# A change to a kernel

A Trainium2 kernel in Tile for eight cores. Each change is traced through the code before it is run; then its result is given, and at the end why.

## The inputs

From the reference program:

~~~python
kernel_name = 'mk_seq_postln_d1_jaxref_r4_711e97'
~~~

The reference program's inputs, by name, type and shape, before any split over the cores:

~~~text
L0_attn_x: bfloat16 [2, 2048, 256]
L0_attn_Wq: bfloat16 [256, 512]
L0_attn_Wk: bfloat16 [256, 512]
L0_attn_Wv: bfloat16 [256, 256]
L0_attn_Wo: bfloat16 [256, 256]
L0_attn_lambda_q1: bfloat16 [16]
L0_attn_lambda_k1: bfloat16 [16]
L0_attn_lambda_q2: bfloat16 [16]
L0_attn_lambda_k2: bfloat16 [16]
L0_attn_gamma: bfloat16 [256]
L0_attn_beta: bfloat16 [256]
L0_ffn_rn_g: bfloat16 [256]
L0_ffn_rn_b: bfloat16 [256]
L0_ffn_router_w: bfloat16 [8, 256]
L0_ffn_router_b: bfloat16 [8]
L0_ffn_ln_g: bfloat16 [8, 256]
L0_ffn_ln_b: bfloat16 [8, 256]
L0_ffn_w1: bfloat16 [8, 256, 1024]
L0_ffn_b1: bfloat16 [8, 1024]
L0_ffn_w2: bfloat16 [8, 1024, 256]
L0_ffn_b2: bfloat16 [8, 256]
~~~

## The kernel

This version passes the check below.

~~~python
import math
import numpy as np
import concourse.bass as bass
import concourse.tile as tile
from concourse import mybir
F32 = mybir.dt.float32
BF = mybir.dt.bfloat16
I32 = mybir.dt.int32
U32 = mybir.dt.uint32
ALU = mybir.AluOpType
ACT = mybir.ActivationFunctionType
AX = mybir.AxisListType
PSUM = bass.MemoryType.PSUM
N_CORES = 8
B, S, D, H, E, I = 2, 2048, 256, 16, 8, 1024
HD = 16
QN = 512
NB = 4
KT = 16
CH = 3
EPS = 1e-5
LAMBDA_INIT = 0.8 - 0.6 * math.exp(-0.3 * 11)
def input_shard_spec():
    return {"L0_attn_x": ("core_a", None, None)}
def kernel(tc: tile.TileContext, ins: dict, outs: list) -> None:
    nc = tc.nc
    x = ins["L0_attn_x"]
    out = outs[0]
    g = {k.replace("L0_attn_", "").replace("L0_ffn_", ""): v for k, v in ins.items()}
    mask_np = np.zeros((128, 2), np.float32)
    for p in range(128):
        mask_np[p, (p // 16) % 2] = 1.0
    mask_d = nc.inline_tensor(mask_np, name="mask_c")
    sel_np = np.zeros((E, E, 128), np.float32)
    for e in range(E):
        sel_np[e, e, :] = 1.0 / 256.0
    sel_d = nc.inline_tensor(sel_np, name="sel_c")
    iota_d = nc.inline_tensor(np.tile(np.arange(8, dtype=np.float32), (128, 1)), name="iota_c")
    from contextlib import ExitStack
    with ExitStack() as st:
        cp = st.enter_context(tc.tile_pool(name="const", bufs=1))
        wp = st.enter_context(tc.tile_pool(name="work", bufs=2))
        pp = st.enter_context(tc.tile_pool(name="probs", bufs=4))
        psb = st.enter_context(tc.tile_pool(name="psb", bufs=2, space=PSUM))
        psa = st.enter_context(tc.tile_pool(name="psa", bufs=1, space=PSUM))
        psm = st.enter_context(tc.tile_pool(name="psm", bufs=1, space=PSUM))
        def big(nm):
            return psb.tile([128, CH * 512], F32, name=nm, tag="big")
        def misc(shape, dt=F32, nm="misc"):
            return psm.tile(shape, dt, name=nm, tag="misc")
        pid = nc.sync.partition_id()
        xg = []
        for j in range(4):
            t = cp.tile([128, 4, D], BF, name=f"xg{j}")
            off = ((pid + j) % 4) * 512
            nc.sync.dma_start(out=t[:], in_=x[0, bass.ds(off, 512), :].rearrange("(t p) d -> p t d", p=128))
            xg.append(t)
        identf = cp.tile([128, 128], F32, name="identf")
        nc.gpsimd.memset(identf[:], 0.0)
        nc.gpsimd.affine_select(out=identf[:], in_=identf[:], pattern=[[-1, 128]], compare_op=ALU.not_equal, fill=1.0, base=0, channel_multiplier=1)
        ident = cp.tile([128, 128], BF, name="ident")
        nc.vector.tensor_copy(out=ident[:], in_=identf[:])
        V = [cp.tile([128, 4, H, HD + 1], BF, name=f"v{j}") for j in range(4)]
        for j in range(4):
            nc.gpsimd.memset(V[j][:], 1.0)
        ones = cp.tile([128, 128], BF, name="ones")
        nc.gpsimd.memset(ones[:], 1.0)
        nhalf = cp.tile([128, 2], F32, name="nhalf")
        nc.gpsimd.memset(nhalf[:], -0.5)
        econ = cp.tile([128, 1], F32, name="econ")
        nc.gpsimd.memset(econ[:], math.e)
        mask = cp.tile([128, 2], F32, name="mask")
        nc.scalar.dma_start(out=mask[:], in_=mask_d[:, :])
        def load_w(nm, cols, eng):
            t = cp.tile([128, 2, cols], BF, name="w_" + nm)
            eng.dma_start(out=t[:], in_=g[nm][:, :].rearrange("(k p) c -> p k c", p=128))
            return t
        wq = load_w("Wq", 512, nc.scalar)
        wk = load_w("Wk", 512, nc.scalar)
        wv = load_w("Wv", 256, nc.scalar)
        wo = load_w("Wo", 256, nc.gpsimd)
        lam_in = cp.tile([128, 4, HD], BF, name="lam_in")
        for i, nm in enumerate(["lambda_q1", "lambda_k1", "lambda_q2", "lambda_k2"]):
            nc.gpsimd.dma_start(out=lam_in[:, i, :], in_=g[nm][None, :].broadcast_to([128, HD]))
        gam = cp.tile([128, D], BF, name="gam")
        nc.gpsimd.dma_start(out=gam[:], in_=g["gamma"][None, :].broadcast_to([128, D]))
        bet = cp.tile([128, D], BF, name="bet")
        nc.gpsimd.dma_start(out=bet[:], in_=g["beta"][None, :].broadcast_to([128, D]))
        rb = cp.tile([128, E], BF, name="rb")
        nc.gpsimd.dma_start(out=rb[:], in_=g["router_b"][None, :].broadcast_to([128, E]))
        iota = cp.tile([128, 8], F32, name="iota")
        nc.gpsimd.dma_start(out=iota[:], in_=iota_d[:, :])
        prm = cp.tile([32, D], BF, name="prm")
        nc.gpsimd.memset(prm[:], 0.0)
        nc.gpsimd.dma_start(out=prm[0:8, :], in_=g["ln_g"][:, :])
        nc.gpsimd.dma_start(out=prm[8:16, :], in_=g["ln_b"][:, :])
        nc.gpsimd.dma_start(out=prm[16:24, :], in_=g["router_w"][:, :])
        nc.gpsimd.dma_start(out=prm[24:25, :], in_=g["rn_g"][None, :])
        nc.gpsimd.dma_start(out=prm[25:26, :], in_=g["rn_b"][None, :])
        b1 = cp.tile([E, I], BF, name="b1")
        nc.gpsimd.dma_start(out=b1[:], in_=g["b1"][:, :])
        sel = cp.tile([E, E, 128], BF, name="sel")
        nc.gpsimd.dma_start(out=sel[:], in_=sel_d[:, :, :])
        b2 = cp.tile([E, D], BF, name="b2")
        nc.gpsimd.dma_start(out=b2[:], in_=g["b2"][:, :])
        w1 = []
        w2 = []
        for e in range(E):
            t = cp.tile([128, 2, I], BF, name=f"w1_{e}")
            nc.sync.dma_start(out=t[:], in_=g["w1"][e].rearrange("(k p) c -> p k c", p=128))
            w1.append(t)
        for e in range(E):
            t = cp.tile([128, 8, D], BF, name=f"w2_{e}")
            nc.sync.dma_start(out=t[:], in_=g["w2"][e].rearrange("(i p) d -> p i d", p=128))
            w2.append(t)
        xT = [cp.tile([128, 2, 512], BF, name=f"xT{j}") for j in range(4)]
        KTt = [[cp.tile([128, 512], BF, name=f"kt{m}_{j}") for j in range(4)] for m in range(4)]
        QZ = [cp.tile([128, 2, QN], BF, name=f"qz{m}") for m in range(4)]
        def transpose_x(j, split=False):
            ps = misc([128, 2, 512], BF, "xt_ps")
            for t in range(4):
                for k in range(2):
                    nc.tensor.transpose(ps[:, k, t * 128:(t + 1) * 128], xg[j][:, t, k * 128:(k + 1) * 128], ident[:])
            nc.vector.tensor_copy(out=xT[j][:], in_=ps[:])
        def q_mm(ps, m, c0, c1):
            for k in range(2):
                nc.tensor.matmul(ps, lhsT=wq[:, k, m * 128:(m + 1) * 128], rhs=xT[0][:, k, c0:c1], start=(k == 0), stop=(k == 1))
        def q_proj(m, c0, c1, ps):
            q_mm(ps, m, c0, c1)
            for s in range(2):
                nc.vector.tensor_scalar(out=QZ[m][:, s, c0:c1], in0=ps, scalar1=mask[:, s:s + 1], scalar2=None, op0=ALU.mult)
        def k_proj(ps, m, j, eng=None):
            for k in range(2):
                nc.tensor.matmul(ps, lhsT=wk[:, k, m * 128:(m + 1) * 128], rhs=xT[j][:, k, :], start=(k == 0), stop=(k == 1))
            if eng is None:
                nc.vector.tensor_copy(out=KTt[m][j][:], in_=ps)
            else:
                nc.scalar.copy(out=KTt[m][j][:], in_=ps)
        def v_proj(ps, j, h, act=False):
            for t in range(2):
                for k in range(2):
                    nc.tensor.matmul(ps[:, t * 256:(t + 1) * 256], lhsT=xT[j][:, k, (2 * h + t) * 128:(2 * h + t + 1) * 128], rhs=wv[:, k, :],
                                     start=(k == 0 and t == 0), stop=(k == 1), skip_group_check=True)
            dst = V[j][:, 2 * h:2 * h + 2, :, 0:HD]
            src = ps.rearrange("p (t h d) -> p t h d", t=2, h=H)
            if act:
                nc.scalar.copy(out=dst, in_=src)
            else:
                nc.vector.tensor_copy(out=dst, in_=src)
        transpose_x(0)
        q_proj(0, 0, 128, psa.tile([128, 512], F32, name="acc")[:, 0:128])
        k_proj(big("k0_ps")[:, 0:512], 0, 0, eng="act")
        def startup_piece(ci, ps):
            if ci == 0:
                v_proj(ps, 0, 0)
                transpose_x(1)
            elif ci == 1:
                v_proj(ps, 0, 1)
            elif ci == 2:
                k_proj(ps, 0, 1)
                transpose_x(2)
            elif ci == 3:
                v_proj(ps, 1, 0)
            elif ci == 4:
                v_proj(ps, 1, 1)
            elif ci == 5:
                k_proj(ps, 0, 2)
                transpose_x(3)
            elif ci == 6:
                v_proj(ps, 2, 0)
            elif ci == 7:
                v_proj(ps, 2, 1)
            elif ci == 8:
                k_proj(ps, 0, 3)
            elif ci == 9:
                v_proj(ps, 3, 0)
            elif ci == 10:
                v_proj(ps, 3, 1)
            elif ci == 11:
                q_proj(0, 128, 512, ps[:, 0:384])
            elif ci == 12:
                q_proj(1, 0, 512, ps)
        prod = wp.tile([128, 2, HD], F32, name="lprod")
        lsum = wp.tile([128, 2], F32, name="lsum")
        nlam = cp.tile([128, 1], F32, name="nlam")
        lv = lam_in[:].rearrange("p (a b) d -> p a b d", a=2)
        nc.vector.tensor_tensor(out=prod[:], in0=lv[:, :, 0, :], in1=lv[:, :, 1, :], op=ALU.mult)
        nc.vector.tensor_reduce(out=lsum[:], in_=prod[:], axis=AX.X, op=ALU.add)
        nc.scalar.activation(out=lsum[:], in_=lsum[:], func=ACT.Exp)
        nc.vector.tensor_tensor(out=nlam[:], in0=lsum[:, 1:2], in1=lsum[:, 0:1], op=ALU.subtract)
        nc.vector.tensor_scalar(out=nlam[:], in0=nlam[:], scalar1=-LAMBDA_INIT, scalar2=None, op0=ALU.add)
        prmT = cp.tile([128, 2, 32], F32, name="prmT")
        dgb = cp.tile([128, 2, E], F32, name="dgb")
        rwT = cp.tile([128, 2, E], F32, name="rwT")
        rbias = cp.tile([128, E], F32, name="rbias")
        def prep_params():
            ps = misc([128, 2, 32], BF, "prm_ps")
            for k in range(2):
                nc.tensor.transpose(ps[:, k, :], prm[:, k * 128:(k + 1) * 128], ident[0:32, 0:32])
            nc.vector.tensor_copy(out=prmT[:], in_=ps[:])
            nc.vector.tensor_tensor(out=dgb[:], in0=prmT[:, :, 8:16], in1=prmT[:, :, 0:8], op=ALU.subtract)
            nc.vector.tensor_scalar(out=dgb[:], in0=dgb[:], scalar1=1.0 / 256.0, scalar2=None, op0=ALU.mult)
            for k in range(2):
                nc.vector.tensor_scalar(out=rwT[:, k, :], in0=prmT[:, k, 16:24], scalar1=prmT[:, k, 24:25], scalar2=None, op0=ALU.mult)
            ps = misc([128, E], F32, "rb_ps")
            for k in range(2):
                bb = wp.tile([128, 128], F32, name="rnb_b")
                nc.vector.tensor_scalar(out=bb[:], in0=ones[:], scalar1=prmT[:, k, 25:26], scalar2=None, op0=ALU.mult)
                nc.tensor.matmul(ps[:], lhsT=bb[:], rhs=prmT[:, k, 16:24], start=(k == 0), stop=(k == 1))
            nc.vector.tensor_tensor(out=rbias[:], in0=ps[:], in1=rb[:], op=ALU.add)
            for b in range(NB):
                nc.gpsimd.tensor_tensor(out=xb[:, b, :], in0=xg[0][:, b, :], in1=bet[:], op=ALU.add)
        xb = cp.tile([128, NB, D], F32, name="xb")
        def prep_w1(e, h):
            ps = misc([128, 512], F32, "beta_ps")
            for k in range(2):
                bb = wp.tile([128, 128], BF, name="dgb_b")
                nc.vector.tensor_scalar(out=bb[:], in0=ones[:], scalar1=dgb[:, k, e:e + 1], scalar2=None, op0=ALU.mult)
                nc.tensor.matmul(ps[:], lhsT=bb[:], rhs=w1[e][:, k, h * 512:(h + 1) * 512], start=(k == 0), stop=False)
            nc.tensor.matmul(ps[:], lhsT=sel[:, e, :], rhs=b1[:, h * 512:(h + 1) * 512], start=False, stop=True)
            for k in range(2):
                sl = w1[e][:, k, h * 512:(h + 1) * 512]
                nc.vector.scalar_tensor_tensor(out=sl, in0=sl, scalar=prmT[:, k, e:e + 1], in1=ps[:], op0=ALU.mult, op1=ALU.add)
        def rsqrt(v, n):
            y = wp.tile([128, n], F32, name=f"rs_o{n}")
            nc.gpsimd.tensor_tensor(out=y[:], in0=v, in1=nhalf[:, 0:n], op=ALU.pow)
            return y[:]
        def stats(src):
            s6 = wp.tile([128, 6], F32, name="bn6")
            mv = wp.tile([128, 2], F32, name="bn2")
            nc.vector.bn_stats(out=s6[:], in_=src)
            nc.vector.bn_aggr(out=mv[:], in_=s6[:])
            return mv
        asb = [cp.tile([128, D], BF, name=f"asb{b}") for b in range(NB)]
        def finalize(b, m, acc):
            av = acc[:, 0:136].rearrange("p (u c) -> p u c", u=8)
            rec = wp.tile([128, 4, 2], F32, name="rec")
            nc.vector.reciprocal(out=rec[:].rearrange("p a b -> p (a b)"), in_=av[:, :, HD])
            nc.vector.tensor_scalar(out=rec[:, :, 1], in0=rec[:, :, 1], scalar1=nlam[:, 0:1], scalar2=None, op0=ALU.mult)
            tmp = wp.tile([128, 4, 2, HD], F32, name="atmp")
            nc.vector.tensor_tensor(out=tmp[:].rearrange("p a b d -> p (a b) d"), in0=av[:, :, 0:HD],
                                    in1=rec[:].rearrange("p a b -> p (a b)").unsqueeze(2).broadcast_to([128, 8, HD]), op=ALU.mult)
            nc.vector.tensor_tensor(out=asb[b][:, m * 64:(m + 1) * 64].rearrange("p (a d) -> p a d", a=4),
                                    in0=tmp[:, :, 0, :], in1=tmp[:, :, 1, :], op=ALU.add)
        xnT = [cp.tile([128, 2, 128], BF, name=f"xnT{b}") for b in range(NB)]
        comb = [cp.tile([128, E], F32, name=f"comb{b}") for b in range(NB)]
        yac = [cp.tile([128, D], F32, name=f"yac{b}") for b in range(NB)]
        hG = [cp.tile([128, 64, 128], BF, name=f"hG{b}") for b in range(1)]
        yout = [cp.tile([128, D], BF, name=f"yout{b}") for b in range(NB)]
        every = [cp.tile([128, N_CORES, D], BF, name=f"every{b}") for b in range(NB)]
        def post(b):
            ps = misc([128, 2, 128], BF, "at_ps")
            for k in range(2):
                nc.tensor.transpose(ps[:, k, :], asb[b][:, k * 128:(k + 1) * 128], ident[:])
            aT = wp.tile([128, 2, 128], BF, name="aT")
            nc.vector.tensor_copy(out=aT[:], in_=ps[:])
            ps = misc([128, D], F32, "wo_ps")
            for k in range(2):
                nc.tensor.matmul(ps[:], lhsT=aT[:, k, :], rhs=wo[:, k, :], start=(k == 0), stop=(k == 1))
            mv = stats(ps[:])
            ve = wp.tile([128, 1], F32, name="ve")
            nc.vector.tensor_scalar(out=ve[:], in0=mv[:, 1:2], scalar1=EPS, scalar2=None, op0=ALU.add)
            r = rsqrt(ve[:], 1)
            t = wp.tile([128, D], F32, name="ln_t")
            nc.vector.scalar_tensor_tensor(out=t[:], in0=ps[:], scalar=mv[:, 0:1], in1=gam[:], op0=ALU.subtract, op1=ALU.mult)
            y = wp.tile([128, D], F32, name="ln_y")
            nc.vector.scalar_tensor_tensor(out=y[:], in0=t[:], scalar=r, in1=xb[:, b, :], op0=ALU.mult, op1=ALU.add)
            mv = stats(y[:])
            vv = wp.tile([128, 2], F32, name="vv")
            nc.vector.tensor_scalar(out=vv[:, 0:1], in0=mv[:, 1:2], scalar1=1.0 + EPS, scalar2=EPS * EPS, op0=ALU.mult, op1=ALU.add)
            nc.vector.tensor_scalar(out=vv[:, 1:2], in0=mv[:, 1:2], scalar1=EPS, scalar2=None, op0=ALU.add)
            r = rsqrt(vv[:], 2)
            xn = wp.tile([128, D], F32, name="xn")
            nc.vector.tensor_scalar(out=xn[:], in0=y[:], scalar1=mv[:, 0:1], scalar2=r[:, 0:1], op0=ALU.subtract, op1=ALU.mult)
            hid = wp.tile([128, D], F32, name="hid")
            nc.gpsimd.tensor_scalar(out=hid[:], in0=y[:], scalar1=mv[:, 0:1], scalar2=r[:, 1:2], op0=ALU.subtract, op1=ALU.mult)
            ps = misc([128, 2, 128], F32, "xn_ps")
            for k in range(2):
                nc.tensor.transpose(ps[:, k, :], xn[:, k * 128:(k + 1) * 128], identf[:])
            nc.vector.tensor_scalar(out=xnT[b][:], in0=ps[:], scalar1=1.0, scalar2=None, op0=ALU.add)
            xnf = wp.tile([128, 2, 128], F32, name="xnf")
            nc.vector.tensor_copy(out=xnf[:], in_=ps[:])
            ps = misc([128, E], F32, "lg_ps")
            for k in range(2):
                nc.tensor.matmul(ps[:], lhsT=xnf[:, k, :], rhs=rwT[:, k, :], start=(k == 0), stop=(k == 1))
            lg = wp.tile([128, E], F32, name="lg")
            nc.vector.tensor_tensor(out=lg[:], in0=ps[:], in1=rbias[:], op=ALU.add)
            mx = wp.tile([128, 8], F32, name="mx")
            nc.vector.max(out=mx[:], in_=lg[:])
            ix = wp.tile([128, 8], U32, name="ix")
            nc.vector.max_index(out=ix[:], in_max=mx[:], in_values=lg[:])
            ixf = wp.tile([128, 8], F32, name="ixf")
            nc.vector.tensor_copy(out=ixf[:], in_=ix[:])
            ww = wp.tile([128, 2], F32, name="ww")
            nc.vector.tensor_tensor(out=ww[:, 1:2], in0=mx[:, 1:2], in1=mx[:, 0:1], op=ALU.subtract)
            nc.gpsimd.tensor_tensor(out=ww[:, 1:2], in0=econ[:], in1=ww[:, 1:2], op=ALU.pow)
            nc.vector.tensor_scalar(out=ww[:, 0:1], in0=ww[:, 1:2], scalar1=1.0, scalar2=None, op0=ALU.add)
            nc.vector.reciprocal(out=ww[:, 0:1], in_=ww[:, 0:1])
            nc.vector.tensor_tensor(out=ww[:, 1:2], in0=ww[:, 1:2], in1=ww[:, 0:1], op=ALU.mult)
            c2 = wp.tile([128, 8], F32, name="c2")
            nc.vector.tensor_scalar(out=comb[b][:], in0=iota[:], scalar1=ixf[:, 0:1], scalar2=ww[:, 0:1], op0=ALU.is_equal, op1=ALU.mult)
            nc.vector.tensor_scalar(out=c2[:], in0=iota[:], scalar1=ixf[:, 1:2], scalar2=ww[:, 1:2], op0=ALU.is_equal, op1=ALU.mult)
            nc.vector.tensor_tensor(out=comb[b][:], in0=comb[b][:], in1=c2[:], op=ALU.add)
            cb = wp.tile([128, E], BF, name="cb")
            nc.vector.tensor_copy(out=cb[:], in_=comb[b][:])
            ps = misc([E, 128], BF, "ct_ps")
            nc.tensor.transpose(ps[:], cb[:], ident[:])
            cT = wp.tile([E, 128], BF, name="cT")
            nc.vector.tensor_copy(out=cT[:], in_=ps[:])
            ps = misc([128, D], F32, "b2_ps")
            nc.tensor.matmul(ps[:], lhsT=cT[:], rhs=b2[:], start=True, stop=True)
            nc.vector.tensor_tensor(out=yac[b][:], in0=ps[:], in1=hid[:], op=ALU.add)
        def ffn1_chunk(b, c0):
            G = hG[0]
            c1 = min(64, c0 + 4 * CH)
            ps = big("g1_ps")
            for c in range(c0, c1):
                e, i = divmod(c, 8)
                for k in range(2):
                    nc.tensor.matmul(ps[:, (c - c0) * 128:(c - c0 + 1) * 128], lhsT=w1[e][:, k, i * 128:(i + 1) * 128],
                                     rhs=xnT[b][:, k, :], start=(k == 0 and (c - c0) % 4 == 0), stop=(k == 1), skip_group_check=True)
            nc.scalar.activation(out=G[:, c0:c1, :].rearrange("p c t -> p (c t)"), in_=ps[:, 0:(c1 - c0) * 128], func=ACT.Gelu)
            return c1
        def ffn1(b):
            c = 0
            while c < 64:
                c = ffn1_chunk(b, c)
        g2ps = {}
        def ffn2(b, e, half, alt=False):
            G = hG[0]
            if half == 0:
                g2ps[b, e] = psa.tile([128, 512], F32, name="acc")[:, 0:D] if alt else misc([128, D], F32, "g2_ps")[:]
            ps = g2ps[b, e]
            for i in range(4 * half, 4 * half + 4):
                nc.tensor.matmul(ps, lhsT=G[:, e * 8 + i, :], rhs=w2[e][:, i, :], start=(i == 0), stop=(i == 7))
            if half == 1:
                nc.vector.scalar_tensor_tensor(out=yac[b][:], in0=ps, scalar=comb[b][:, e:e + 1], in1=yac[b][:], op0=ALU.mult, op1=ALU.add)
        from concourse.kernels.custom_comms.mesh import tile_mesh_allgather_device
        of = out[:, :, :].rearrange("n s d -> (n s) d").rearrange("(r b p) d -> p r b d", p=128, b=NB)
        def final(b):
            mv = stats(yac[b][:])
            ve = wp.tile([128, 1], F32, name="ve2")
            nc.vector.tensor_scalar(out=ve[:], in0=mv[:, 1:2], scalar1=EPS, scalar2=None, op0=ALU.add)
            r = rsqrt(ve[:], 1)
            nc.vector.tensor_scalar(out=yout[b][:], in0=yac[b][:], scalar1=mv[:, 0:1], scalar2=r, op0=ALU.subtract, op1=ALU.mult)
            tile_mesh_allgather_device(tc, every[b][:], yout[b][:], "R p f -> S p R f", replica_groups=[list(range(N_CORES))])
            nc.sync.dma_start(out=of[:, :, b, :], in_=every[b][:])
        banks = [(b, m, kp, hh) for b in range(NB) for m in range(4) for kp in range(KT // 2) for hh in range(4)]
        NST = 32
        chunks = [banks[i:i + 2] for i in range(0, NST, 2)] + [banks[i:i + CH] for i in range(NST, len(banks), CH)]
        accs = {}
        def qk(ci):
            ps = big("s_ps")
            for r in range(2):
                for j, (b, m, kp, hh) in enumerate(chunks[ci]):
                    kt = 2 * kp + r
                    rows = slice(32 * hh, 32 * hh + 32)
                    nc.tensor.matmul(ps[:, j * 512 + r * 256:j * 512 + r * 256 + 256],
                                     lhsT=KTt[m][kt // 4][rows, (kt % 4) * 128:(kt % 4 + 1) * 128],
                                     rhs=QZ[m][rows, :, b * 128:(b + 1) * 128], start=(r == 0), stop=True, skip_group_check=True)
            if ci * 2 < NST:
                startup_piece(ci, ps[:, 1024:1536])
            return ps
        def exp(ci, ps):
            n = len(chunks[ci]) * 512
            p = pp.tile([128, CH * 512], BF, name="p_sb")
            nc.scalar.activation(out=p[:, 0:n], in_=ps[:, 0:n], func=ACT.Exp, scale=0.25)
            return p
        def av(ci, p):
            for j, (b, m, kp, hh) in enumerate(chunks[ci]):
                if (b, m) not in accs:
                    accs[(b, m)] = psa.tile([128, 512], F32, name="acc")
                acc = accs[(b, m)]
                h = m * 4 + hh
                for r in range(2):
                    kt = 2 * kp + r
                    for s in range(2):
                        u = 2 * hh + s
                        o = j * 512 + r * 256 + s * 128
                        nc.tensor.matmul(acc[:, u * 17:(u + 1) * 17], lhsT=p[:, o:o + 128],
                                         rhs=V[kt // 4][:, kt % 4, h, :], start=(kt == 0 and u == 0), stop=(kt == KT - 1), skip_group_check=True)
                if kp == KT // 2 - 1 and hh == 3:
                    finalize(b, m, acc)
        work = {}
        def at(ci, fn, *a):
            work.setdefault(ci, []).append((fn, a))
        def k_late(m, j):
            k_proj(misc([128, 512], F32, "k_ps")[:], m, j)
        def q_late(m):
            q_proj(m, 0, 512, misc([128, 512], F32, "q_ps")[:])
        n0 = NST // 2
        gl = 32.0 / CH
        for j in range(4):
            at(9 + j, k_late, 1, j)
        for m in range(2, 4):
            base = n0 + int((m - 2) * gl)
            at(base + 1, q_late, m)
            for j in range(4):
                at(base + 2 + 2 * j, k_late, m, j)
        at(n0 + 10, prep_params)
        for e in range(E):
            for h in range(2):
                at(n0 + 18 + (e * 2 + h) * 3 // 2, prep_w1, e, h)
        for b in range(NB - 1):
            base = n0 + int(((b + 1) * 4 - 1) * gl) + 3
            at(base, post, b)
            at(base + 12, ffn1, b)
            for e in range(E):
                at(base + 14 + 2 * e, ffn2, b, e, 0)
                at(base + 15 + 2 * e, ffn2, b, e, 1)
            at(base + 16 + 2 * E, final, b)
        n = len(chunks)
        pend = []
        s_ps = qk(0)
        for ci in range(n):
            p = exp(ci, s_ps)
            if ci + 1 < n:
                s_ps = qk(ci + 1)
            pend.append((ci, p))
            if len(pend) > 1:
                av(*pend.pop(0))
            for fn, a in work.get(ci, []):
                fn(*a)
        for pr in pend:
            av(*pr)
        b = NB - 1
        post(b)
        c, done = 0, 0
        while c < 64:
            c = ffn1_chunk(b, c)
            while done < (c - 12) // 8 or (c == 64 and done < E):
                ffn2(b, done, 0, alt=done % 2 == 1)
                ffn2(b, done, 1)
                done += 1
        final(b)
~~~

## The check

Each version is built for the chip and then run in the instruction-level simulator with its race detector on. The run must end, and the outputs must be finite and agree with the reference within bounds. A version can fail by a data race, a semaphore race, a deadlock, NaN or inf, wrong values, a read of memory that it has not written, or a refusal by the build. The simulator fills memory that was never written with NaN and refuses most reads of bytes that still belong to an earlier tile. Tile gives a tile its slot at its first write; tiles of one tag take their slots in the order in which the code first writes them, while other ready work may be reordered; a deadlock over slots is found when the kernel is built.

## Change 1, to the kernel above

~~~diff
--- before.py
+++ after.py
@@ -35,6 +35,10 @@
     for e in range(E):
         sel_np[e, e, :] = 1.0 / 256.0
     sel_d = nc.inline_tensor(sel_np, name="sel_c")
+    ind_np = np.zeros((128, 8), np.float32)
+    for p in range(128):
+        ind_np[p, p // 16] = 1.0
+    ind_d = nc.inline_tensor(ind_np, name="ind_c")
     iota_d = nc.inline_tensor(np.tile(np.arange(8, dtype=np.float32), (128, 1)), name="iota_c")
     from contextlib import ExitStack
     with ExitStack() as st:
@@ -44,6 +48,9 @@
         psb = st.enter_context(tc.tile_pool(name="psb", bufs=2, space=PSUM))
         psa = st.enter_context(tc.tile_pool(name="psa", bufs=1, space=PSUM))
         psm = st.enter_context(tc.tile_pool(name="psm", bufs=1, space=PSUM))
+        early = ExitStack()
+        ep = early.enter_context(tc.tile_pool(name="early", bufs=1))
+        ew = early.enter_context(tc.tile_pool(name="earlyw", bufs=2))
         def big(nm):
             return psb.tile([128, CH * 512], F32, name=nm, tag="big")
         def misc(shape, dt=F32, nm="misc"):
@@ -51,7 +58,7 @@
         pid = nc.sync.partition_id()
         xg = []
         for j in range(4):
-            t = cp.tile([128, 4, D], BF, name=f"xg{j}")
+            t = ep.tile([128, 4, D], BF, name=f"xg{j}")
             off = ((pid + j) % 4) * 512
             nc.sync.dma_start(out=t[:], in_=x[0, bass.ds(off, 512), :].rearrange("(t p) d -> p t d", p=128))
             xg.append(t)
@@ -62,7 +69,7 @@
         nc.vector.tensor_copy(out=ident[:], in_=identf[:])
         V = [cp.tile([128, 4, H, HD + 1], BF, name=f"v{j}") for j in range(4)]
         for j in range(4):
-            nc.gpsimd.memset(V[j][:], 1.0)
+            nc.gpsimd.memset(V[j][:, :, :, HD:HD + 1], 1.0)
         ones = cp.tile([128, 128], BF, name="ones")
         nc.gpsimd.memset(ones[:], 1.0)
         nhalf = cp.tile([128, 2], F32, name="nhalf")
@@ -71,38 +78,40 @@
         nc.gpsimd.memset(econ[:], math.e)
         mask = cp.tile([128, 2], F32, name="mask")
         nc.scalar.dma_start(out=mask[:], in_=mask_d[:, :])
-        def load_w(nm, cols, eng):
-            t = cp.tile([128, 2, cols], BF, name="w_" + nm)
+        def load_w(nm, cols, eng, pool):
+            t = pool.tile([128, 2, cols], BF, name="w_" + nm)
             eng.dma_start(out=t[:], in_=g[nm][:, :].rearrange("(k p) c -> p k c", p=128))
             return t
-        wq = load_w("Wq", 512, nc.scalar)
-        wk = load_w("Wk", 512, nc.scalar)
-        wv = load_w("Wv", 256, nc.scalar)
-        wo = load_w("Wo", 256, nc.gpsimd)
+        wk = load_w("Wk", 512, nc.scalar, ep)
+        wq = load_w("Wq", 512, nc.scalar, ep)
+        wv = load_w("Wv", 256, nc.scalar, ep)
         lam_in = cp.tile([128, 4, HD], BF, name="lam_in")
         for i, nm in enumerate(["lambda_q1", "lambda_k1", "lambda_q2", "lambda_k2"]):
-            nc.gpsimd.dma_start(out=lam_in[:, i, :], in_=g[nm][None, :].broadcast_to([128, HD]))
-        gam = cp.tile([128, D], BF, name="gam")
-        nc.gpsimd.dma_start(out=gam[:], in_=g["gamma"][None, :].broadcast_to([128, D]))
+            nc.sync.dma_start(out=lam_in[:, i, :], in_=g[nm][None, :].broadcast_to([128, HD]))
+        ind = cp.tile([128, 8], BF, name="ind")
+        nc.gpsimd.dma_start(out=ind[:], in_=ind_d[:, :])
         bet = cp.tile([128, D], BF, name="bet")
-        nc.gpsimd.dma_start(out=bet[:], in_=g["beta"][None, :].broadcast_to([128, D]))
-        rb = cp.tile([128, E], BF, name="rb")
-        nc.gpsimd.dma_start(out=rb[:], in_=g["router_b"][None, :].broadcast_to([128, E]))
-        iota = cp.tile([128, 8], F32, name="iota")
-        nc.gpsimd.dma_start(out=iota[:], in_=iota_d[:, :])
+        nc.sync.dma_start(out=bet[:], in_=g["beta"][None, :].broadcast_to([128, D]))
         prm = cp.tile([32, D], BF, name="prm")
         nc.gpsimd.memset(prm[:], 0.0)
-        nc.gpsimd.dma_start(out=prm[0:8, :], in_=g["ln_g"][:, :])
-        nc.gpsimd.dma_start(out=prm[8:16, :], in_=g["ln_b"][:, :])
-        nc.gpsimd.dma_start(out=prm[16:24, :], in_=g["router_w"][:, :])
-        nc.gpsimd.dma_start(out=prm[24:25, :], in_=g["rn_g"][None, :])
-        nc.gpsimd.dma_start(out=prm[25:26, :], in_=g["rn_b"][None, :])
+        nc.sync.dma_start(out=prm[0:8, :], in_=g["ln_g"][:, :])
+        nc.sync.dma_start(out=prm[8:16, :], in_=g["ln_b"][:, :])
+        nc.sync.dma_start(out=prm[16:24, :], in_=g["router_w"][:, :])
+        nc.sync.dma_start(out=prm[24:25, :], in_=g["rn_g"][None, :])
+        nc.sync.dma_start(out=prm[25:26, :], in_=g["rn_b"][None, :])
+        gam = cp.tile([128, D], BF, name="gam")
+        nc.sync.dma_start(out=gam[:], in_=g["gamma"][None, :].broadcast_to([128, D]))
+        rb = cp.tile([128, E], BF, name="rb")
+        nc.sync.dma_start(out=rb[:], in_=g["router_b"][None, :].broadcast_to([128, E]))
+        wo = load_w("Wo", 256, nc.sync, cp)
+        iota = cp.tile([128, 8], F32, name="iota")
+        nc.sync.dma_start(out=iota[:], in_=iota_d[:, :])
         b1 = cp.tile([E, I], BF, name="b1")
-        nc.gpsimd.dma_start(out=b1[:], in_=g["b1"][:, :])
+        nc.sync.dma_start(out=b1[:], in_=g["b1"][:, :])
         sel = cp.tile([E, E, 128], BF, name="sel")
         nc.gpsimd.dma_start(out=sel[:], in_=sel_d[:, :, :])
         b2 = cp.tile([E, D], BF, name="b2")
-        nc.gpsimd.dma_start(out=b2[:], in_=g["b2"][:, :])
+        nc.sync.dma_start(out=b2[:], in_=g["b2"][:, :])
         w1 = []
         w2 = []
         for e in range(E):
@@ -113,7 +122,8 @@
             t = cp.tile([128, 8, D], BF, name=f"w2_{e}")
             nc.sync.dma_start(out=t[:], in_=g["w2"][e].rearrange("(i p) d -> p i d", p=128))
             w2.append(t)
-        xT = [cp.tile([128, 2, 512], BF, name=f"xT{j}") for j in range(4)]
+        xT = [ep.tile([128, 2, 512], BF, name=f"xT{j}") for j in range(4)]
+        xb = cp.tile([128, NB, D], F32, name="xb")
         KTt = [[cp.tile([128, 512], BF, name=f"kt{m}_{j}") for j in range(4)] for m in range(4)]
         QZ = [cp.tile([128, 2, QN], BF, name=f"qz{m}") for m in range(4)]
         def transpose_x(j, split=False):
@@ -147,9 +157,11 @@
                 nc.scalar.copy(out=dst, in_=src)
             else:
                 nc.vector.tensor_copy(out=dst, in_=src)
+        ET = mybir.EngineType
+        st.enter_context(tc.manual_schedule(engines={ET.PE, ET.Activation, ET.DVE}))
         transpose_x(0)
+        k_proj(big("k0_ps")[:, 0:512], 0, 0, eng="act")
         q_proj(0, 0, 128, psa.tile([128, 512], F32, name="acc")[:, 0:128])
-        k_proj(big("k0_ps")[:, 0:512], 0, 0, eng="act")
         def startup_piece(ci, ps):
             if ci == 0:
                 v_proj(ps, 0, 0)
@@ -180,15 +192,16 @@
                 q_proj(0, 128, 512, ps[:, 0:384])
             elif ci == 12:
                 q_proj(1, 0, 512, ps)
-        prod = wp.tile([128, 2, HD], F32, name="lprod")
-        lsum = wp.tile([128, 2], F32, name="lsum")
         nlam = cp.tile([128, 1], F32, name="nlam")
-        lv = lam_in[:].rearrange("p (a b) d -> p a b d", a=2)
-        nc.vector.tensor_tensor(out=prod[:], in0=lv[:, :, 0, :], in1=lv[:, :, 1, :], op=ALU.mult)
-        nc.vector.tensor_reduce(out=lsum[:], in_=prod[:], axis=AX.X, op=ALU.add)
-        nc.scalar.activation(out=lsum[:], in_=lsum[:], func=ACT.Exp)
-        nc.vector.tensor_tensor(out=nlam[:], in0=lsum[:, 1:2], in1=lsum[:, 0:1], op=ALU.subtract)
-        nc.vector.tensor_scalar(out=nlam[:], in0=nlam[:], scalar1=-LAMBDA_INIT, scalar2=None, op0=ALU.add)
+        def lam_fn():
+            prod = wp.tile([128, 2, HD], F32, name="lprod")
+            lsum = wp.tile([128, 2], F32, name="lsum")
+            lv = lam_in[:].rearrange("p (a b) d -> p a b d", a=2)
+            nc.vector.tensor_tensor(out=prod[:], in0=lv[:, :, 0, :], in1=lv[:, :, 1, :], op=ALU.mult)
+            nc.vector.tensor_reduce(out=lsum[:], in_=prod[:], axis=AX.X, op=ALU.add)
+            nc.scalar.activation(out=lsum[:], in_=lsum[:], func=ACT.Exp)
+            nc.vector.tensor_tensor(out=nlam[:], in0=lsum[:, 1:2], in1=lsum[:, 0:1], op=ALU.subtract)
+            nc.vector.tensor_scalar(out=nlam[:], in0=nlam[:], scalar1=-LAMBDA_INIT, scalar2=None, op0=ALU.add)
         prmT = cp.tile([128, 2, 32], F32, name="prmT")
         dgb = cp.tile([128, 2, E], F32, name="dgb")
         rwT = cp.tile([128, 2, E], F32, name="rwT")
@@ -210,7 +223,6 @@
             nc.vector.tensor_tensor(out=rbias[:], in0=ps[:], in1=rb[:], op=ALU.add)
             for b in range(NB):
                 nc.gpsimd.tensor_tensor(out=xb[:, b, :], in0=xg[0][:, b, :], in1=bet[:], op=ALU.add)
-        xb = cp.tile([128, NB, D], F32, name="xb")
         def prep_w1(e, h):
             ps = misc([128, 512], F32, "beta_ps")
             for k in range(2):
@@ -242,18 +254,95 @@
                                     in1=rec[:].rearrange("p a b -> p (a b)").unsqueeze(2).broadcast_to([128, 8, HD]), op=ALU.mult)
             nc.vector.tensor_tensor(out=asb[b][:, m * 64:(m + 1) * 64].rearrange("p (a d) -> p a d", a=4),
                                     in0=tmp[:, :, 0, :], in1=tmp[:, :, 1, :], op=ALU.add)
-        xnT = [cp.tile([128, 2, 128], BF, name=f"xnT{b}") for b in range(NB)]
+        GROUPS = [(0, 1), (2,), (3,)]
+        GOF = {0: (0, 0), 1: (0, 1), 2: (1, 0), 3: (2, 0)}
+        xnT = [cp.tile([128, 2, 128 * len(gr)], BF, name=f"xnT{i}") for i, gr in enumerate(GROUPS)]
         comb = [cp.tile([128, E], F32, name=f"comb{b}") for b in range(NB)]
         yac = [cp.tile([128, D], F32, name=f"yac{b}") for b in range(NB)]
-        hG = [cp.tile([128, 64, 128], BF, name=f"hG{b}") for b in range(1)]
         yout = [cp.tile([128, D], BF, name=f"yout{b}") for b in range(NB)]
-        every = [cp.tile([128, N_CORES, D], BF, name=f"every{b}") for b in range(NB)]
-        def post(b):
+        aslow = [cp.tile([128, D], BF, name=f"aslow{b}") for b in range(NB)]
+        for b in range(NB):
+            nc.gpsimd.memset(aslow[b][:], 0.0)
+        red = cp.tile([8, 4, 8], F32, name="red")
+        flag = cp.tile([128, 1], I32, name="flag")
+        LIM = (4.0 * 60.0) ** 2
+        def g_sq(m, j):
+            ps = misc([8, 512], F32, "sq_ps")
+            if j < 4:
+                sq = ew.tile([128, 512], BF, name="ksq")
+                nc.gpsimd.tensor_tensor(out=sq[:], in0=KTt[m][j][:], in1=KTt[m][j][:], op=ALU.mult)
+                nc.tensor.matmul(ps[:], lhsT=ind[:], rhs=sq[:], start=True, stop=True)
+            else:
+                for s in range(2):
+                    sq = ew.tile([128, 512], BF, name="ksq")
+                    nc.gpsimd.tensor_tensor(out=sq[:], in0=QZ[m][:, s, :], in1=QZ[m][:, s, :], op=ALU.mult)
+                    nc.tensor.matmul(ps[:], lhsT=ind[:], rhs=sq[:], start=(s == 0), stop=(s == 1))
+            nc.vector.tensor_reduce(out=red[:, m, j:j + 1], in_=ps[:], axis=AX.X, op=ALU.max)
+        def g_flag():
+            bd = wp.tile([8, 4], F32, name="g_bd")
+            nc.vector.tensor_reduce(out=bd[:], in_=red[:, :, 0:4], axis=AX.X, op=ALU.max)
+            nc.vector.tensor_tensor(out=bd[:], in0=bd[:], in1=red[:, :, 4], op=ALU.mult)
+            nc.vector.tensor_scalar(out=bd[:], in0=bd[:], scalar1=LIM, scalar2=None, op0=ALU.is_le)
+            ok = wp.tile([8, 1], F32, name="g_ok")
+            nc.vector.tensor_reduce(out=ok[:], in_=bd[:], axis=AX.X, op=ALU.min)
+            nc.vector.tensor_scalar(out=ok[:], in0=ok[:], scalar1=-1.0, scalar2=1.0, op0=ALU.mult, op1=ALU.add)
+            un = wp.tile([8, 128], BF, name="g_un")
+            nc.vector.tensor_scalar(out=un[:], in0=ones[0:8, :], scalar1=ok[:, 0:1], scalar2=None, op0=ALU.mult)
+            ps = misc([128, 1], F32, "fl_ps")
+            nc.tensor.matmul(ps[:], lhsT=un[:], rhs=ones[0:8, 0:1], start=True, stop=True)
+            nc.vector.tensor_copy(out=flag[:], in_=ps[:])
+        def slow_head(ps, pt, b, m, hh, s, t0):
+            rows = slice(32 * hh, 32 * hh + 32)
+            h = m * 4 + hh
+            qs = QZ[m][rows, s, b * 128:(b + 1) * 128]
+            mx = wp.tile([128, 4], F32, name="sl_mx")
+            for j in range(4):
+                nc.tensor.matmul(ps[:, 0:512], lhsT=qs, rhs=KTt[m][j][rows, :], start=True, stop=True)
+                nc.vector.tensor_reduce(out=mx[:, j:j + 1], in_=ps[:, 0:512], axis=AX.X, op=ALU.max)
+            nm = wp.tile([128, 1], F32, name="sl_nm")
+            nc.vector.tensor_reduce(out=nm[:], in_=mx[:], axis=AX.X, op=ALU.max)
+            nc.vector.tensor_scalar(out=nm[:], in0=nm[:], scalar1=-0.25, scalar2=None, op0=ALU.mult)
+            o = ps[:, 1024:1024 + HD + 1]
+            for j in range(4):
+                nc.tensor.matmul(ps[:, 0:512], lhsT=qs, rhs=KTt[m][j][rows, :], start=True, stop=True)
+                p = wp.tile([128, 512], BF, name="sl_p")
+                nc.scalar.activation(out=p[:], in_=ps[:, 0:512], func=ACT.Exp, scale=0.25, bias=nm[:, 0:1])
+                for t in range(4):
+                    nc.tensor.transpose(pt[:, t * 128:(t + 1) * 128], p[:, t * 128:(t + 1) * 128], ident[:])
+                pT = wp.tile([128, 512], BF, name="sl_pT")
+                nc.vector.tensor_copy(out=pT[:], in_=pt[:])
+                for t in range(4):
+                    nc.tensor.matmul(o, lhsT=pT[:, t * 128:(t + 1) * 128], rhs=V[j][:, t, h, :], start=(j == 0 and t == 0), stop=(j == 3 and t == 3))
+            r = wp.tile([128, 1], F32, name="sl_r")
+            nc.vector.reciprocal(out=r[:], in_=ps[:, 1024 + HD:1024 + HD + 1])
+            if s == 0:
+                nc.vector.tensor_scalar(out=t0[:], in0=ps[:, 1024:1024 + HD], scalar1=r[:, 0:1], scalar2=None, op0=ALU.mult)
+            else:
+                nc.vector.tensor_scalar(out=r[:], in0=r[:], scalar1=nlam[:, 0:1], scalar2=None, op0=ALU.mult)
+                nc.vector.scalar_tensor_tensor(out=aslow[b][:, h * HD:(h + 1) * HD], in0=ps[:, 1024:1024 + HD], scalar=r[:, 0:1], in1=t0[:],
+                                               op0=ALU.mult, op1=ALU.add)
+        def g_if():
+            fv = nc.values_load(flag[0:1, 0:1], engines=[ET.PE, ET.Activation, ET.DVE])
+            ps = big("sl_ps")
+            pt = misc([128, 512], BF, "sl_pt")
+            with tc.If(fv > 0):
+                for b in range(NB):
+                    for m in range(4):
+                        for hh in range(4):
+                            t0 = wp.tile([128, HD], F32, name="sl_t0")
+                            for s in range(2):
+                                slow_head(ps, pt, b, m, hh, s, t0)
+        T = {}
+        def p0(b):
+            nc.vector.copy_predicated(out=asb[b][:], mask=flag[:].broadcast_to([128, D]), data=aslow[b][:])
             ps = misc([128, 2, 128], BF, "at_ps")
             for k in range(2):
                 nc.tensor.transpose(ps[:, k, :], asb[b][:, k * 128:(k + 1) * 128], ident[:])
             aT = wp.tile([128, 2, 128], BF, name="aT")
             nc.vector.tensor_copy(out=aT[:], in_=ps[:])
+            T[b] = [aT]
+        def p1(b):
+            aT, = T[b]
             ps = misc([128, D], F32, "wo_ps")
             for k in range(2):
                 nc.tensor.matmul(ps[:], lhsT=aT[:, k, :], rhs=wo[:, k, :], start=(k == 0), stop=(k == 1))
@@ -274,12 +363,19 @@
             nc.vector.tensor_scalar(out=xn[:], in0=y[:], scalar1=mv[:, 0:1], scalar2=r[:, 0:1], op0=ALU.subtract, op1=ALU.mult)
             hid = wp.tile([128, D], F32, name="hid")
             nc.gpsimd.tensor_scalar(out=hid[:], in0=y[:], scalar1=mv[:, 0:1], scalar2=r[:, 1:2], op0=ALU.subtract, op1=ALU.mult)
+            T[b] = [xn, hid]
+        def p2(b):
+            xn, hid = T[b]
+            gi, go = GOF[b]
             ps = misc([128, 2, 128], F32, "xn_ps")
             for k in range(2):
                 nc.tensor.transpose(ps[:, k, :], xn[:, k * 128:(k + 1) * 128], identf[:])
-            nc.vector.tensor_scalar(out=xnT[b][:], in0=ps[:], scalar1=1.0, scalar2=None, op0=ALU.add)
+            nc.vector.tensor_scalar(out=xnT[gi][:, :, go * 128:(go + 1) * 128], in0=ps[:], scalar1=1.0, scalar2=None, op0=ALU.add)
             xnf = wp.tile([128, 2, 128], F32, name="xnf")
             nc.vector.tensor_copy(out=xnf[:], in_=ps[:])
+            T[b] = [xnf, hid]
+        def p3(b):
+            xnf, hid = T[b]
             ps = misc([128, E], F32, "lg_ps")
             for k in range(2):
                 nc.tensor.matmul(ps[:], lhsT=xnf[:, k, :], rhs=rwT[:, k, :], start=(k == 0), stop=(k == 1))
@@ -287,13 +383,16 @@
             nc.vector.tensor_tensor(out=lg[:], in0=ps[:], in1=rbias[:], op=ALU.add)
             mx = wp.tile([128, 8], F32, name="mx")
             nc.vector.max(out=mx[:], in_=lg[:])
+            ww = wp.tile([128, 2], F32, name="ww")
+            nc.vector.tensor_tensor(out=ww[:, 1:2], in0=mx[:, 1:2], in1=mx[:, 0:1], op=ALU.subtract)
+            nc.gpsimd.tensor_tensor(out=ww[:, 1:2], in0=econ[:], in1=ww[:, 1:2], op=ALU.pow)
             ix = wp.tile([128, 8], U32, name="ix")
             nc.vector.max_index(out=ix[:], in_max=mx[:], in_values=lg[:])
             ixf = wp.tile([128, 8], F32, name="ixf")
             nc.vector.tensor_copy(out=ixf[:], in_=ix[:])
-            ww = wp.tile([128, 2], F32, name="ww")
-            nc.vector.tensor_tensor(out=ww[:, 1:2], in0=mx[:, 1:2], in1=mx[:, 0:1], op=ALU.subtract)
-            nc.gpsimd.tensor_tensor(out=ww[:, 1:2], in0=econ[:], in1=ww[:, 1:2], op=ALU.pow)
+            T[b] = [hid, ww, ixf]
+        def p4(b):
+            hid, ww, ixf = T[b]
             nc.vector.tensor_scalar(out=ww[:, 0:1], in0=ww[:, 1:2], scalar1=1.0, scalar2=None, op0=ALU.add)
             nc.vector.reciprocal(out=ww[:, 0:1], in_=ww[:, 0:1])
             nc.vector.tensor_tensor(out=ww[:, 1:2], in0=ww[:, 1:2], in1=ww[:, 0:1], op=ALU.mult)
@@ -303,36 +402,56 @@
             nc.vector.tensor_tensor(out=comb[b][:], in0=comb[b][:], in1=c2[:], op=ALU.add)
             cb = wp.tile([128, E], BF, name="cb")
             nc.vector.tensor_copy(out=cb[:], in_=comb[b][:])
+            T[b] = [hid, cb]
+        def p5(b):
+            hid, cb = T[b]
             ps = misc([E, 128], BF, "ct_ps")
             nc.tensor.transpose(ps[:], cb[:], ident[:])
             cT = wp.tile([E, 128], BF, name="cT")
             nc.vector.tensor_copy(out=cT[:], in_=ps[:])
+            T[b] = [hid, cT]
+        def p6(b):
+            hid, cT = T[b]
             ps = misc([128, D], F32, "b2_ps")
             nc.tensor.matmul(ps[:], lhsT=cT[:], rhs=b2[:], start=True, stop=True)
             nc.vector.tensor_tensor(out=yac[b][:], in0=ps[:], in1=hid[:], op=ALU.add)
-        def ffn1_chunk(b, c0):
-            G = hG[0]
-            c1 = min(64, c0 + 4 * CH)
+        POST = [(p0, 0), (p1, 1), (p2, 5), (p3, 6), (p4, 8), (p5, 9), (p6, 10)]
+        hg = {}
+        def g1(gi, c0):
+            w = 128 * len(GROUPS[gi])
+            per = CH * 512 // w
+            pb = 512 // w
+            c1 = min(64, c0 + per)
+            if gi == 0 and c0 == 0:
+                early.close()
+                hg["pool"] = st.enter_context(tc.tile_pool(name="hgp", bufs=1))
+                hg[0] = hg["pool"].tile([128, 64, 256], BF, name="hG", tag="hG")
+            if gi == 1 and c0 == 0:
+                hg[1] = hg[2] = hg["pool"].tile([128, 64, 256], BF, name="hG2", tag="hG")
+            G = hg[gi][:, :, 0:256] if gi == 0 else hg[gi][:].rearrange("p c (u t) -> p (c u) t", u=2)[:, (gi - 1) * 64:gi * 64, :]
             ps = big("g1_ps")
             for c in range(c0, c1):
                 e, i = divmod(c, 8)
                 for k in range(2):
-                    nc.tensor.matmul(ps[:, (c - c0) * 128:(c - c0 + 1) * 128], lhsT=w1[e][:, k, i * 128:(i + 1) * 128],
-                                     rhs=xnT[b][:, k, :], start=(k == 0 and (c - c0) % 4 == 0), stop=(k == 1), skip_group_check=True)
-            nc.scalar.activation(out=G[:, c0:c1, :].rearrange("p c t -> p (c t)"), in_=ps[:, 0:(c1 - c0) * 128], func=ACT.Gelu)
+                    nc.tensor.matmul(ps[:, (c - c0) * w:(c - c0 + 1) * w], lhsT=w1[e][:, k, i * 128:(i + 1) * 128],
+                                     rhs=xnT[gi][:, k, :], start=(k == 0 and (c - c0) % pb == 0), stop=(k == 1), skip_group_check=True)
+            nc.scalar.activation(out=G[:, c0:c1, :].rearrange("p c t -> p (c t)"), in_=ps[:, 0:(c1 - c0) * w], func=ACT.Gelu)
             return c1
-        def ffn1(b):
+        def g1_all(gi):
             c = 0
             while c < 64:
-                c = ffn1_chunk(b, c)
+                c = g1(gi, c)
         g2ps = {}
-        def ffn2(b, e, half, alt=False):
-            G = hG[0]
+        def g2(b, e, half, alt=False):
+            gi, go = GOF[b]
+            G = hg[gi]
             if half == 0:
                 g2ps[b, e] = psa.tile([128, 512], F32, name="acc")[:, 0:D] if alt else misc([128, D], F32, "g2_ps")[:]
             ps = g2ps[b, e]
             for i in range(4 * half, 4 * half + 4):
-                nc.tensor.matmul(ps, lhsT=G[:, e * 8 + i, :], rhs=w2[e][:, i, :], start=(i == 0), stop=(i == 7))
+                c = e * 8 + i
+                lh = G[:, c, go * 128:(go + 1) * 128] if gi == 0 else G[:].rearrange("p c (u t) -> p (c u) t", u=2)[:, (gi - 1) * 64 + c, :]
+                nc.tensor.matmul(ps, lhsT=lh, rhs=w2[e][:, i, :], start=(i == 0), stop=(i == 7))
             if half == 1:
                 nc.vector.scalar_tensor_tensor(out=yac[b][:], in0=ps, scalar=comb[b][:, e:e + 1], in1=yac[b][:], op0=ALU.mult, op1=ALU.add)
         from concourse.kernels.custom_comms.mesh import tile_mesh_allgather_device
@@ -343,8 +462,9 @@
             nc.vector.tensor_scalar(out=ve[:], in0=mv[:, 1:2], scalar1=EPS, scalar2=None, op0=ALU.add)
             r = rsqrt(ve[:], 1)
             nc.vector.tensor_scalar(out=yout[b][:], in0=yac[b][:], scalar1=mv[:, 0:1], scalar2=r, op0=ALU.subtract, op1=ALU.mult)
-            tile_mesh_allgather_device(tc, every[b][:], yout[b][:], "R p f -> S p R f", replica_groups=[list(range(N_CORES))])
-            nc.sync.dma_start(out=of[:, :, b, :], in_=every[b][:])
+            ev = wp.tile([128, N_CORES, D], BF, name="every")
+            tile_mesh_allgather_device(tc, ev[:], yout[b][:], "R p f -> S p R f", replica_groups=[list(range(N_CORES))])
+            nc.sync.dma_start(out=of[:, :, b, :], in_=ev[:])
         banks = [(b, m, kp, hh) for b in range(NB) for m in range(4) for kp in range(KT // 2) for hh in range(4)]
         NST = 32
         chunks = [banks[i:i + 2] for i in range(0, NST, 2)] + [banks[i:i + CH] for i in range(NST, len(banks), CH)]
@@ -389,26 +509,33 @@
         def q_late(m):
             q_proj(m, 0, 512, misc([128, 512], F32, "q_ps")[:])
         n0 = NST // 2
-        gl = 32.0 / CH
+        at(12, lam_fn)
         for j in range(4):
             at(9 + j, k_late, 1, j)
         for m in range(2, 4):
-            base = n0 + int((m - 2) * gl)
+            base = n0 + int((m - 2) * 32 / CH)
             at(base + 1, q_late, m)
             for j in range(4):
                 at(base + 2 + 2 * j, k_late, m, j)
-        at(n0 + 10, prep_params)
+        for i in range(20):
+            at(14 + (i * 7) // 5, g_sq, i // 5, i % 5)
+        at(43, g_flag)
+        at(45, g_if)
+        at(26, prep_params)
         for e in range(E):
             for h in range(2):
-                at(n0 + 18 + (e * 2 + h) * 3 // 2, prep_w1, e, h)
+                at(46 + (e * 2 + h) * 2, prep_w1, e, h)
+        def fin_ci(b):
+            return n0 + -(-((b + 1) * 128 - NST) // CH) + 1
         for b in range(NB - 1):
-            base = n0 + int(((b + 1) * 4 - 1) * gl) + 3
-            at(base, post, b)
-            at(base + 12, ffn1, b)
-            for e in range(E):
-                at(base + 14 + 2 * e, ffn2, b, e, 0)
-                at(base + 15 + 2 * e, ffn2, b, e, 1)
-            at(base + 16 + 2 * E, final, b)
+            for fn, d in POST:
+                at(fin_ci(b) + d, fn, b)
+        at(fin_ci(1) + 7, g1_all, 0)
+        for e in range(E):
+            for h in range(4):
+                at(fin_ci(1) + 8 + e * 4 + h, g2, h // 2, e, h % 2)
+        at(fin_ci(1) + 12 + 32, final, 0)
+        at(fin_ci(1) + 14 + 32, final, 1)
         n = len(chunks)
         pend = []
         s_ps = qk(0)
@@ -419,17 +546,47 @@
             pend.append((ci, p))
             if len(pend) > 1:
                 av(*pend.pop(0))
-            for fn, a in work.get(ci, []):
+            for fn, a in work.pop(ci, []):
                 fn(*a)
+        L = NB - 1
+        c = g1(1, 0)
         for pr in pend:
             av(*pr)
-        b = NB - 1
-        post(b)
-        c, done = 0, 0
+        for ci in sorted(work):
+            for fn, a in work[ci]:
+                fn(*a)
+        c = g1(1, c)
+        p0(L)
+        c = g1(1, c)
+        p1(L)
         while c < 64:
-            c = ffn1_chunk(b, c)
-            while done < (c - 12) // 8 or (c == 64 and done < E):
-                ffn2(b, done, 0, alt=done % 2 == 1)
-                ffn2(b, done, 1)
-                done += 1
-        final(b)
+            c = g1(1, c)
+        g2(2, 0, 0, alt=True)
+        g2(2, 0, 1)
+        g2(2, 1, 0)
+        g2(2, 1, 1)
+        p2(L)
+        c = g1(2, 0)
+        p3(L)
+        p4(L)
+        c = g1(2, c)
+        g2(2, 2, 0, alt=True)
+        g2(2, 2, 1)
+        p5(L)
+        g2(2, 3, 0, alt=True)
+        g2(2, 3, 1)
+        p6(L)
+        jobs = [(2, e) for e in range(4, E)] + [(L, e) for e in range(E)]
+        i = 0
+        while jobs or c < 64:
+            if c < 64:
+                c = g1(2, c)
+            for _ in range(2):
+                if jobs and (jobs[0][0] == 2 or jobs[0][1] * 8 + 8 <= c - 12 or c == 64):
+                    b, e = jobs.pop(0)
+                    g2(b, e, 0, alt=i % 2 == 1)
+                    g2(b, e, 1)
+                    i += 1
+                    if (b, e) == (2, E - 1):
+                        final(2)
+        final(L)
~~~

### Trace

**Step 1. Hunks in order.**
- `ind_np`/`ind_d`: new [128, 8] group indicator.
- New SBUF pools `early` (bufs=1) and `earlyw` (bufs=2); `xg`, `wq`, `wk`, `wv`, `xT` move to `ep`.
- `V` memset narrows to column 16. Most loads move from gpsimd to sync. `xb` is declared earlier.
- `tc.manual_schedule(engines={ET.PE, ET.Activation, ET.DVE})` covers everything from `transpose_x(0)` on.
- `k_proj`/`q_proj` are swapped at startup; the lambda code becomes `lam_fn`.
- `xnT` is grouped as (0,1),(2),(3); new `aslow`, `red`, `flag`.
- New `g_sq`, `g_flag`, `slow_head`, `g_if`, using `misc` and `big` tiles.
- `post` splits into `p0`..`p6`; `ffn1`/`ffn2` become `g1`/`g2` with `hG` in a late pool, tag `hG`.
- `every` moves to `wp`. The work table and the tail are rewritten.

**Step 2. Startup order.** PE now runs as written. `startup_piece(2)` writes KTt[0][1], which is first needed at kt=4, kp=2, so at chunk 4. Piece 5 writes j=2, needed at chunk 8; piece 8 writes j=3, needed at chunk 12. V[0] tiles 2 and 3 come from piece 1 and are needed by av(2). `q_proj(1, 0, 512, ps)` is in piece 12, and m=1 starts at bank 32, chunk 16. `k_late(1, 3)` at 12 needs xT[3], which `transpose_x(3)` wrote in piece 5. Each producer precedes its consumer.

**Step 3. V and nlam.** The memset fills only column 16. `dst = V[j][:, 2 * h:2 * h + 2, :, 0:HD]` fills 0..15 for all eight (j, h) pairs, in pieces 0, 1, 3, 4, 6, 7, 9, 10. `nlam` is written by `at(12, lam_fn)`; the first `finalize` is at bank 31, which is in chunk 15 and is handled by av in iteration 16. No unwritten byte is read.

**Step 4. Guard inputs.** `g_sq` for i=10..14 (m=2) runs at 28, 29, 30, 32, 33; K for m=2 is made at 18, 20, 22, 24 and Q at 17. For m=3, i=15..19 run at 35..40; `base` is 26, so Q is at 27 and K at 28..34. `red` columns 0..4 are all written before `g_flag` at 43; columns 5..7 are never read. The GpSimd multiplies take SBUF operands only. `flag` and `aslow` exist before `p0(0)` at 49.

**Step 5. The If block.** Does `sl_ps` lock the two `big` slots? At ci=45, exp(45) has been issued and qk(46) holds the other slot. `sl_ps` gets slot 45, and its accessors all lie inside the If, before qk(47). Output `o` is at columns 1024..1040, bank 2 of the tile, while scores use bank 0, so `start=True` on scores does not clear the bits of `o`. `sl_pt` is likewise entered and left inside g_if. That closes.

**Step 6. Pools and space.** `early.close()` comes at `g1_all(0)`. The latest users of those pools are g_sq at 40, k_late at 34, q_late at 27 and `prep_params` at 26. `hG` takes 64*256*2 = 32768 bytes. With constants near 125 KB, `pp` 12 KB and `wp` about 30 KB, the total is about 200 KB against about 208 KiB, some 12 KB clear. `hG2` has the same tag; its first write is in the tail, after the last g2 of blocks 0 and 1.

**Step 7. Work table numbers.** fin_ci(0) = 16 + 32 + 1 = 49. fin_ci(1) = 16 + 75 + 1 = 92. fin_ci(2) = 16 + 118 + 1 = 135. For b=1: p0 at 92, p1 at 93, p2 at 97, p3 at 98, p4 at 100, p5 at 101, p6 at 102. `g1_all` is at 99. `at(fin_ci(1) + 8 + e * 4 + h, g2, h // 2, e, h % 2)` gives g2(0,0,0) at 100, g2(0,0,1) at 101, g2(1,0,0) at 102, and so on to 131.

**Step 8. The single misc slot across 100 and 101.** `psm` has `bufs=1`, and every `misc()` tile has `tag="misc"`. In ci=100, p4(1) uses no PSUM; then g2(0,0,0) takes `misc([128, D], F32, "g2_ps")` since `alt` is False, and issues four matmuls, i=0..3. The tile stays live: `g2ps[b, e]` is used again by half 1 for i=4..7 and by the DVE `scalar_tensor_tensor`.

Which item runs first in ci=101? The POST loop calls `at` before the g2 loop, and `at` appends. So `work[101]` is [p5(1), g2(0,0,1)]. p5(1) does `ps = misc([E, 128], BF, "ct_ps")` and `nc.tensor.transpose(ps[:], cb[:], ident[:])`.

That transpose is the first write of `ct_ps`, so it needs the one misc slot. The slot belongs to g2_ps(0,0) until matmuls i=4..7 and the DVE read finish. Those matmuls are written after the transpose, on the same engine.

**Step 9. Could a reordering rescue it?** Without a fixed order the scheduler could issue the half-1 matmuls first, since they need no new slot. Here `manual_schedule` names PE, Activation and DVE, and it is entered before this code. Its body is not printed; by its name and arguments it holds those engines to written order. Then PE stands at the transpose, waiting for a release whose accessors are behind it in PE's own stream. The Trainium skill's PSUM page says matmuls start and complete in program order, so hardware does not break the cycle either.

**Step 10. Was this pairing present before?** The old half 0/half 1 pairs ran at 65..80 for b=0, while `prep_w1` ended at 56 and post(1) was at 93, so no misc tile fell between the halves. The old scheduler was also free to reorder. The overlap comes from splitting post and starting g2 at +8 with p5 at +9.

**Step 11. Other pairs.** In ci=102, p6(1) precedes g2(1,0,0), and g2(0,0) is closed, so that is harmless. p0(2) starts at 135, after 131. In the tail, halves are adjacent and alternate tiles use `acc` only after the last `finalize`. k_late, g_sq and prep_w1 each open and close their misc tile within one call. Only the 100/101 pair crosses.

**Step 12. Weighing.** The slot cycle needs no particular data or timing; it is fixed by the work table plus in-order PE, and a build that places slots would meet it before any simulated value exists. Space, the If block, guard inputs and early pools closed. The remaining doubt is the unseen strictness of `manual_schedule`. The forecast is a slot deadlock between `g2_ps` and `ct_ps`, found while building.

Verdict before the run: it deadlocks (chance of passing: 7 in 100).

### Result

The version deadlocked.

~~~text
concourse.bass_interp.DeadlockException: Deadlock detected!
Tile ct_ps_11859 (needed by I-11860, InstMatmult from kernel.py::409) is waiting for a slot of tag 'misc' of pool 'psm' (bufs=1); all of that tag's slots are held by g2_ps_11833.
If the tiles on a line above must be live at the same time, raise bufs= for their tag or give some of them another tag.
Core 0, ins I-11862, InstTensorCopy from kernel.py::411 deadlocked waiting for instruction I-11860, InstMatmult from kernel.py::409 to complete in instruction I-11862
Core 0, ins I-11863, InstMatmult from kernel.py::454 deadlocked waiting for instruction I-11860, InstMatmult from kernel.py::409 to start in instruction I-11863
Core 0, ins I-11864, InstMatmult from kernel.py::454 deadlocked waiting for instruction I-11863, InstMatmult from kernel.py::454 to start in instruction I-11864
Core 0, ins I-11865, InstMatmult from kernel.py::454 deadlocked waiting for instruction I-11864, InstMatmult from kernel.py::454 to start in instruction I-11865
Core 0, ins I-11867, InstTensorScalarPtr from kernel.py::456 deadlocked waiting for instruction I-11866, InstMatmult from kernel.py::454 to complete in instruction I-11867
Core 0, ins I-11867, InstTensorScalarPtr from kernel.py::456 deadlocked waiting for instruction I-11862, InstTensorCopy from kernel.py::411 to start in instruction I-11867
Core 0, ins I-11871, InstMatmult from kernel.py::478 deadlocked waiting for instruction I-11866, InstMatmult from kernel.py::454 to start in instruction I-11871
Core 0, ins I-11872, InstMatmult from kernel.py::478 deadlocked waiting for instruction I-11871, InstMatmult from kernel.py::478 to start in instruction I-11872
Core 0, ins I-11873, InstMatmult from kernel.py::478 deadlocked waiting f
~~~

## Trying a fix

Step 8 of the trace found this. I-11860 is p5(1)'s transpose for ct_ps_11859; g2_ps_11833 holds the single misc slot, and I-11863 to I-11865 are the half-1 matmuls behind it. Offset 9 would put p6(1) between the halves, so offset 10 is needed.

~~~diff
--- before.py
+++ after.py
@@ -534,5 +534,5 @@
         for e in range(E):
             for h in range(4):
-                at(fin_ci(1) + 8 + e * 4 + h, g2, h // 2, e, h % 2)
+                at(fin_ci(1) + 10 + e * 4 + h, g2, h // 2, e, h % 2)
         at(fin_ci(1) + 12 + 32, final, 0)
         at(fin_ci(1) + 14 + 32, final, 1)
~~~

g2 now runs from 102 to 133. At 102 the append order puts p6(1) before g2(0,0,0), and half 1 follows at 103 with no misc tile between. p0(2) comes at 135, final(0) at 136. No space is added. Faults hidden so far could lie in the If block, the late pool hgp, or the two-buffer every tile shared by four gathers, so moderate doubt remains. Chance of passing: 77 in 100.

The patched version passed the check.

The run confirms that starting g2 at 102 cures the fault for the check: the build orders every instruction, and outputs agree with the reference. Space, the If block, the late pool and the `every` tiles raised no fault there; no run tested those hunks alone, and the patched version was not run on a chip. The patch gives up g2 work at 100 and 101, beside `p4(1)` and `p5(1)`. Whether the drawn inputs take the `If` arm is not printed, so the pass need not have exercised `slow_head`. The half-1 matmuls behind the transpose are four, I-11863 to I-11866; the try left out the last.

## Why change 1 failed

The transpose into `ct_ps` waits for the slot of `g2_ps`, and the half-1 matmuls that must run before `g2_ps` is released stand behind that transpose on PE. When every slot of a tag is held, a new tile's first write must not come before work that a needed release depends on, where written order on an engine makes that work wait for the write, directly or through what waits for it. The rule comes from `bufs=1`, the append order of `at`, and the "to start" waits in the message, which show written order on PE and DVE. Before the change, `ffn2` for b=1 also held the slot over pairs of iterations, 107 to 122, but `post(1)` at 93 and `post(2)` at 136 stayed outside.

On a chip. The build stops while the instructions are being ordered, so no program exists and nothing reaches a chip.

The trace in hindsight. The forecast of a slot deadlock was right. Steps 8 and 9 decided it, and both hold. The recount gives fin_ci values of 49, 92 and 135, g2 running from 100 to 131, and old halves for b=0 at 65 to 80, as the trace has them. Step 9 rested on an unprinted `manual_schedule` body; the message settles its doubt. The pass of the patched version, with only the g2 start moved, agrees with step 11, that no other pair crosses, and with the closings on space, the If block and the early pools.

To carry over. When a change fixes engine order and interleaves work by an iteration table, list for each tag the iterations where a tile is opened and finished, the append order within one iteration included. Where a new tile of the tag is first written while all its slots are held, check that the remaining uses of some held tile can finish without waiting for that write, directly or through an engine's written order.
